# A change to a kernel

A Trainium2 kernel in raw Bass. Each change is traced through the code before it is run; then its result is given, and at the end why.

## The inputs

From the reference program:

~~~python
kernel_name = 'mk_adj_ffn_d1_adj_r2_494dba'
_drawn_inputs = setup_inputs
def setup_inputs(seed: int=0):
    np.random.seed(seed)
    _w = jnp.asarray
    def _rec_inputs():
        import jax
        import jax.numpy as jnp
        _gk = jax.random.key(seed)
        x = -0.0002928 + 1 * jax.random.normal(jax.random.fold_in(_gk, 1), (32, 256, 256), jnp.float32)
        _a = jax.random.bernoulli(jax.random.fold_in(_gk, 2), 0.0625, (32, 256, 256))
        adj = _a.astype(jnp.int32)
        return (x, adj)
    x, adj = _rec_inputs()
    def _L0_gnn_setup():
        import jax, jax.numpy as jnp
        import numpy as np
        NEG_SLOPE = 0.2
        key = jax.random.key(seed)
        k1, k2, k3, k4, k5 = jax.random.split(key, 5)
        B, N, H = (8, 512, 256)
        node_features = jax.random.normal(k1, (B, N, H), dtype=jnp.float32)
        adjacency_matrix = jax.random.randint(k2, (B, N, N), 0, 2, dtype=jnp.int32)
        scale = 1.0 / np.sqrt(2 * H)
        attn_w_src = jax.random.uniform(k3, (H,), jnp.float32, -scale, scale)
        attn_w_dst = jax.random.uniform(k4, (H,), jnp.float32, -scale, scale)
        attn_b = jax.random.uniform(k5, (1,), jnp.float32, -scale, scale)
        return {'node_features': node_features, 'adjacency_matrix': adjacency_matrix, 'attn_w_src': attn_w_src, 'attn_w_dst': attn_w_dst, 'attn_b': attn_b}
    _L0_gnn_all = _L0_gnn_setup()
    _L0_gnn_in = {k: v for k, v in _L0_gnn_all.items() if k in ('attn_w_src', 'attn_w_dst', 'attn_b')}
    del _L0_gnn_all
    def _L0_ffn_setup():
        import jax, jax.numpy as jnp
        import numpy as np
        H = 256
        FF = 4 * H
        E = 8
        K = 2
        B, S = (4, 2048)
        key = jax.random.key(seed)
        ks = jax.random.split(key, 4)
        s = 0.02
        return {'x': jax.random.normal(ks[0], (B, S, H), dtype=jnp.float32), 'Wg': jax.random.normal(ks[1], (H, E), dtype=jnp.float32) * s, 'bg': jnp.zeros((E,), dtype=jnp.float32), 'W1': jax.random.normal(ks[2], (E, H, FF), dtype=jnp.float32) * s, 'b1': jnp.zeros((E, FF), dtype=jnp.float32), 'W2': jax.random.normal(ks[3], (E, FF, H), dtype=jnp.float32) * s, 'b2': jnp.zeros((E, H), dtype=jnp.float32)}
    _L0_ffn_all = _L0_ffn_setup()
    _L0_ffn_in = {k: v for k, v in _L0_ffn_all.items() if k in ('Wg', 'bg', 'W1', 'b1', 'W2', 'b2')}
    del _L0_ffn_all
    return {'x': x, 'adj': adj, 'L0_gnn_attn_w_src': _L0_gnn_in['attn_w_src'], 'L0_gnn_attn_w_dst': _L0_gnn_in['attn_w_dst'], 'L0_gnn_attn_b': _L0_gnn_in['attn_b'], 'L0_ffn_Wg': _L0_ffn_in['Wg'], 'L0_ffn_bg': _L0_ffn_in['bg'], 'L0_ffn_W1': _L0_ffn_in['W1'], 'L0_ffn_b1': _L0_ffn_in['b1'], 'L0_ffn_W2': _L0_ffn_in['W2'], 'L0_ffn_b2': _L0_ffn_in['b2']}
def setup_inputs(seed=0):
    import zlib
    import numpy as np
    out = dict(_drawn_inputs(seed))
    spreads = {'L0_ffn_bg': (0.0, 0.1), 'L0_ffn_b1': (0.0, 0.35), 'L0_ffn_b2': (0.0, 0.1)}
    factors = {}
    for name, (base, spread) in spreads.items():
        noise = np.random.default_rng([zlib.crc32(name.encode()), seed]).standard_normal(out[name].shape)
        drawn = base * np.exp(spread * noise) if base else spread * noise
        out[name] = jnp.asarray(drawn.astype(out[name].dtype))
    for name, factor in factors.items():
        out[name] = (out[name] * factor).astype(out[name].dtype)
    return out
~~~

## The kernel

This version passes the check below. Parts that the changes do not touch are left out, as marked.

~~~python
from contextlib import ExitStack
import concourse.bass as bass
from concourse import mybir
F32 = mybir.dt.float32
F16 = mybir.dt.float16
BF16 = mybir.dt.bfloat16
I32 = mybir.dt.int32
ALU = mybir.AluOpType
ACT = mybir.ActivationFunctionType
AX = mybir.AxisListType
P = 128
GRAPHS = 32
N = 256
H = 256
E = 8
FF = 1024
RB = N // P
KT = H // P
FT = FF // P
TOKENS = GRAPHS * N
TRASH = P
TILE = 256
SUB = TILE // P
TILES = (2 * TOKENS) // TILE + E - 1
REGION = TOKENS + TILE
NULL_BASE = E * REGION
WORDS = H + 4
EPS = 1e-5
SLOPE = 0.2
BIG = 1e30
WSCALE = 256.0
U = 8
BATCH = 4
COLS = BATCH * RB
HALF = KT * FF
STAGES = 45
class At:
    def __init__(self, unit, m, o):
        self.unit, self.m, self.o = unit, m, o
        self.i = unit * m + o
    def back(self, n):
        return At(self.unit, self.m, self.o - n)
    def slot(self, n):
        return self.o % n
    def turn(self, n):
        return (self.unit // n) * self.m + self.o // n
    def within(self, n):
        return not isinstance(self.i, int) or 0 <= self.i < n
    def past(self, n):
        return not isinstance(self.i, int) or self.i >= n
def capped(value, n):
    return min(value, n) if isinstance(value, int) else value
def build_gat_moe(nc, x, adj, w_src, w_dst, attn_b, w_gate, b_gate, w1, b1, w2, b2, out):
    rows = nc.dram_tensor("expert_rows", [NULL_BASE + TILE, WORDS], F32, kind="Internal").ap()
# ... lines 55 to 60 left out
    with ctx:
        def sb(name, shape, dt):
            return ctx.enter_context(nc.sbuf_tensor(name, shape, dt))[tuple(slice(0, n) for n in shape)]
        def sem(name):
            return ctx.enter_context(nc.semaphore(name))
        ctx.enter_context(nc.allow_non_contiguous_dma(reason="a few small vectors"))
        ctx.enter_context(nc.allow_low_precision(reason="places are whole numbers below 2^24"))
        W = sb("W", [P, E * 4 * HALF], F16)
# ... lines 69 to 88 left out
        rowbuf = row_region[:, :].rearrange("p (c w) -> p c w", w=WORDS)
# ... lines 90 to 109 left out
        before = sb("before", [P, P], BF16)
        minus_eye = sb("minus_eye", [P, RB, N], F32)
        rank = sb("rank", [P, COLS, E], F32)
# ... lines 113 to 133 left out
        ad = [sb(f"ad{i}", [P, RB, 2], F32) for i in range(2)]
        rmax = sb("rmax", [P, RB], F32)
        rz = sb("rz", [P, RB], F32)
        rm = sb("rm", [P, RB], F32)
        ebias = [sb(f"ebias{i}", [P, 2, RB], F32) for i in range(2)]
        rinv = sb("rinv", [P, RB], F32)
        lg = sb("lg", [P, COLS, E], F32)
        lg2 = sb("lg2", [P, COLS, E], F32)
        hit = sb("hit", [P, COLS, E], F32)
        first = sb("first", [P, COLS, E], F32)
        second = sb("second", [P, COLS, E], F32)
        top1 = sb("top1", [P, COLS], F32)
        top2 = sb("top2", [P, COLS], F32)
        rank1 = sb("rank1", [P, COLS], F32)
        rank2 = sb("rank2", [P, COLS], F32)
        sel = sb("sel", [P, COLS, E], BF16)
        gate_e = sb("gate_e", [P, COLS], F32)
        gate_w1 = sb("gate_w1", [P, COLS], F32)
        slot_f = sb("slot_f", [P, COLS, E], F32)
        slot_s = sb("slot_s", [P, COLS, E], F32)
        slot_1 = sb("slot_1", [P, 2 * COLS], I32)
        slot_2 = sb("slot_2", [P, 2 * COLS], I32)
        free_at = sb("free_at", [P, E], F32)
# ... lines 157 to 161 left out
        past = e1_both[:, 0:TILES * (E + 1)].rearrange("p (t e) -> p t e", e=E + 1)
# ... lines 163 to 168 left out
        bank = [ctx.enter_context(nc.psum_tensor(f"bank{i}", [P, 512], F32)) for i in range(4)]
        o_ps = ctx.enter_context(nc.psum_tensor("o_ps", [P, RB, 512], F32))
        bank += [None, None] + [ctx.enter_context(nc.psum_tensor(f"bank{i}", [P, 512], F32)) for i in (6, 7)]
        nfT_ps = bank[0][:, :].rearrange("p (k n) -> p k n", k=KT)
        s_ps = bank[1][:, :].rearrange("p (r n) -> p r n", r=RB)
        probsT_ps = bank[2][:, :].rearrange("p (j n) -> p j n", j=RB)
        xnT_ps = bank[6][:, :].rearrange("p (k n) -> p k n", k=KT)
        small = bank[7]
        ad_ps = small[:, 0:RB * 2].rearrange("p (r a) -> p r a", r=RB)
        lg_ps = bank[3][:, 0:RB * E].rearrange("p (r e) -> p r e", r=RB)
        pre_ps = bank[3][:, 64:64 + COLS * E].rearrange("p (c e) -> p c e", c=COLS)
        tot_ps = bank[3][:, 128:128 + E]
        b1T_ps = small[:, 256:256 + E * FT]
# ... lines 182 to 205 left out
        ad_copied = sem("ad_copied")
        diag_ready = sem("diag_ready")
        mask_ready = sem("mask_ready")
        scores_ready = sem("scores_ready")
        rowmax_steps = sem("rowmax_steps")
        exp_ready = sem("exp_ready")
# ... lines 212 to 220 left out
        logits_copied = sem("logits_copied")
        choose_steps = sem("choose_steps")
        prefix_ready = sem("prefix_ready")
        gate_exp = sem("gate_exp")
        rows_free = sem("rows_free")
        place_steps = sem("place_steps")
# ... lines 227 to 245 left out
        def settle(eng, who):
            eng.sem_inc(passed[who], 1)
        CONSTS = 23
        CHOOSE = 13
        PLACE = 12
        PLAN = 18
        def ticks(eng, tick):
            for k in range(2 * U):
                tick(At(U, k // U, k % U))
            with eng.Fori(2, GRAPHS // U) as m:
                for k in range(U):
                    tick(At(U, m, k))
            for k in range(GRAPHS, STAGES):
                tick(At(U, k // U, k % U))
        SPLIT_STEPS = 2 * ((E - 2 + 1) // 2) + 1
        TURNS = (TILES - SPLIT_STEPS) // 2 - 1
# ... lines 262 to 270 left out
        def w_at(e, part):
            return (e * 4 + part) * HALF
# ... lines 273 to 314 left out
            def tick(k):
                store_x2(k.back(9))
                if not (isinstance(k.i, int) and k.i == 1):
                    load_adj(k.back(1))
                if not (isinstance(k.i, int) and k.i == 0):
                    load_x(k)
                if isinstance(k.i, int) and k.i == U - 1:
                    load_w(0)
                    load_w(1)
                    sp.wait_ge(vconst_done, 1)
                    sp.dma_start(out[TOKENS:TOKENS + TRASH, :], template[:, 0, 0:H]).then_inc(trash_zeroed, 16)
                if isinstance(k.i, int) and k.i == GRAPHS + 2:
                    sp.wait_ge(const_steps, CONSTS)
                    sp.dma_start(rows[NULL_BASE:NULL_BASE + TILE, :].rearrange("(s p) w -> p s w", p=P),
                                 template[:, :, :]).then_inc(padded, 16)
# ... lines 330 to 358 left out
        def _(pool):
            done = [0]
            def const(ins):
                done[0] += 1
                ins.then_inc(const_steps, 1)
                pool.wait_ge(const_steps, done[0])
# ... lines 365 to 399 left out
            def root1(g):
                if g.within(GRAPHS):
                    pool.wait_ge(stats1_steps, 4 * (g.i + 1))
                    if g.past(1):
                        pool.wait_ge(root1_steps, 2 * g.i)
                    settle(pool, "pool")
                    nc.gpsimd.tensor_tensor(var1[:, :], mv1[g.slot(2)][:, :, 1], eps[:, :], ALU.add)\
                        .then_inc(root1_steps, 1)
                    pool.wait_ge(root1_steps, 2 * g.i + 1)
                    if g.past(2):
                        pool.wait_ge(nf_ready, 2 * (g.i - 1))
                    settle(pool, "pool")
                    nc.gpsimd.tensor_tensor(rstd1[g.slot(2)][:, :], var1[:, :], minus_half[:, :], ALU.pow)\
                        .then_inc(root1_steps, 1)
# ... lines 414 to 427 left out
            def scatter(g):
                if g.within(GRAPHS):
                    pool.wait_ge(xn_ready, 2 * (g.i + 1))
                    pool.wait_ge(place_steps, PLACE * (g.turn(BATCH) + 1))
                    settle(pool, "pool")
                    for r in range(RB):
                        c = RB * g.slot(8) + r
                        for places in (slot_1, slot_2):
                            nc.gpsimd.indirect_dma_start(rows, bass.IndirectOffsetOnAxis(ap=places[:, c:c + 1], axis=0),
                                                         rowbuf[:, c, :], None).then_inc(scatter_done[g.slot(8)], 16)
            def free(g):
                if g.within(GRAPHS):
                    pool.wait_ge(scatter_done[g.slot(8)], 64 * (g.turn(8) + 1))
                    pool.sem_inc(rows_free, 1)
            def tick(k):
                scatter(k.back(13))
                root1(k)
                root2(k.back(5))
                free(k.back(13))
            pool.sem_inc(rows_free, 8)
            ticks(pool, tick)
            for i, s in enumerate(x2_stored):
# ... lines 450 to 470 left out
        def _(sc):
            nc_act = nc.scalar.activation
            def exps(g):
                if g.within(GRAPHS):
                    sc.wait_ge(rowmax_steps, 5 * (g.i + 1))
                    if g.past(2):
                        sc.wait_ge(probs_turned, g.i - 1)
                    for r in range(RB):
                        nc_act(e1[g.slot(2)][:, r, :], s_ps[:, r, :], ACT.Exp,
                               bias=ebias[g.slot(2)][:, 0, r:r + 1]).then_inc(exp_ready, 1)
                        nc_act(e2[g.slot(2)][:, r, :], s_ps[:, r, :], ACT.Exp,
                               bias=ebias[g.slot(2)][:, 1, r:r + 1], scale=SLOPE).then_inc(exp_ready, 1)
            def normalise(g):
                if g.within(GRAPHS):
                    sc.wait_ge(shift1_ready, g.i + 1)
                    if g.past(4):
                        sc.wait_ge(attn_ready, g.i - 3)
                    p = g.slot(2)
                    for r in range(RB):
                        nc_act(nf[g.slot(4)][:, r, 0:H], xb[g.slot(8)][:, r, :], ACT.Identity,
                               bias=shift1[p][:, r:r + 1], scale=rstd1[p][:, r:r + 1]).then_inc(nf_ready, 1)
            def copy_nfT(g):
                if g.within(GRAPHS):
                    sc.wait_ge(nfT_ready, g.i + 1)
                    if g.past(2):
                        sc.wait_ge(ad_ready, g.i - 1)
                    nc_act(nfT[g.slot(2)], nfT_ps, ACT.Copy).then_inc(nfT_copied, 1)
            def copy_probsT(g):
                if g.within(GRAPHS):
                    sc.wait_ge(probs_turned, g.i + 1)
                    if g.past(2):
                        sc.wait_ge(attn_ready, g.i - 1)
                    nc_act(probsT[g.slot(2)], probsT_ps, ACT.Copy).then_inc(probsT_ready, 1)
            def normalise2(g):
                if g.within(GRAPHS):
                    sc.wait_ge(shift2_ready, g.i + 1)
                    sc.wait_ge(rows_free, g.i + 1)
                    p = g.slot(2)
                    for r in range(RB):
                        nc_act(rowbuf[:, RB * g.slot(8) + r, 0:H], x2[g.slot(4)][:, r, :], ACT.Identity,
                               bias=shift2[p][:, r:r + 1], scale=rstd2[p][:, r:r + 1]).then_inc(xn_ready, 1)
            def copy_xnT(g):
                if g.within(GRAPHS):
                    sc.wait_ge(xnT_ready, g.i + 1)
                    if g.past(2):
                        sc.wait_ge(logits_ready, g.i - 1)
                    nc_act(xnT[g.slot(2)], xnT_ps, ACT.Copy).then_inc(xnT_copied, 1)
            def gate(b):
                sc.wait_ge(choose_steps, CHOOSE * (b + 1))
                nc_act(gate_e[:, :], gate_e[:, :], ACT.Exp).then_inc(gate_exp, 1)
            def split_hi(q):
                sc.wait_ge(w_in[q % 2], 16 * (q // 2 + 1))
# ... lines 523 to 526 left out
                a = w_at(q // 2, 2 * (q % 2))
                nc_act(W[:, a:a + HALF], stage[q % 2][:, :], ACT.Copy, scale=WSCALE).then_inc(w_hi, 1)
            def tick(k):
                normalise2(k.back(6))
                normalise(k.back(1))
                exps(k.back(3))
                copy_probsT(k.back(4))
                copy_nfT(k.back(1))
                copy_xnT(k.back(6))
                b = k.back(11)
                if k.o % BATCH == 3 and b.within(GRAPHS):
                    gate(b.turn(BATCH))
            sc.wait_ge(const_steps, 3)
            nc_act(gate_e[:, 0:1], ones[:, 0:1], ACT.Exp).then_inc(passed["act"], 1)
            sc.wait_ge(passed["act"], 1)
            ticks(sc, tick)
# ... lines 543 to 584 left out
        def _(dve):
# ... lines 586 to 595 left out
            def stats1(g):
                if g.within(GRAPHS):
                    dve.wait_ge(x_in[g.slot(8)], 16 * (g.turn(8) + 1))
                    if g.past(1):
                        dve.wait_ge(stats1_steps, 4 * g.i)
                    for r in range(RB):
                        v.bn_stats(stat1[:, r, :], xb[g.slot(8)][:, r, :]).then_inc(stats1_steps, 1)
                    dve.wait_ge(stats1_steps, 4 * g.i + 2)
                    if g.past(2):
                        dve.wait_ge(shift1_ready, g.i - 1)
                    settle(dve, "dve")
                    for r in range(RB):
                        v.bn_aggr(mv1[g.slot(2)][:, r, :], stat1[:, r, :]).then_inc(stats1_steps, 1)
            def stats2(g):
                if g.within(GRAPHS):
                    dve.wait_ge(x2_steps, 3 * (g.i + 1))
                    if g.past(1):
                        dve.wait_ge(stats2_steps, 4 * g.i)
                    for r in range(RB):
                        v.bn_stats(stat2[:, r, :], x2[g.slot(4)][:, r, :]).then_inc(stats2_steps, 1)
                    dve.wait_ge(stats2_steps, 4 * g.i + 2)
                    if g.past(2):
                        dve.wait_ge(shift2_ready, g.i - 1)
                    settle(dve, "dve")
                    for r in range(RB):
                        v.bn_aggr(mv2[g.slot(2)][:, r, :], stat2[:, r, :]).then_inc(stats2_steps, 1)
            def shifts1(g):
                if g.within(GRAPHS):
                    dve.wait_ge(root1_steps, 2 * (g.i + 1))
                    if g.past(2):
                        dve.wait_ge(nf_ready, 2 * (g.i - 1))
                    p = g.slot(2)
                    v.scalar_tensor_tensor(out=shift1[p][:, :], in0=mv1[p][:, :, 0], scalar=-1.0, in1=rstd1[p][:, :],
                                           op0=ALU.mult, op1=ALU.mult).then_inc(shift1_ready, 1)
            def shifts2(g):
                if g.within(GRAPHS):
                    dve.wait_ge(root2_steps, 2 * (g.i + 1))
                    if g.past(2):
                        dve.wait_ge(xn_ready, 2 * (g.i - 1))
                    p = g.slot(2)
                    v.scalar_tensor_tensor(out=shift2[p][:, :], in0=mv2[p][:, :, 0], scalar=-1.0, in1=rstd2[p][:, :],
                                           op0=ALU.mult, op1=ALU.mult).then_inc(shift2_ready, 1)
            def mask(g):
                if g.within(GRAPHS):
                    dve.wait_ge(adj_in[g.slot(4)], 16 * (g.turn(4) + 1))
                    if g.past(2):
                        dve.wait_ge(scores_ready, g.i - 1)
                    v.tensor_tensor(noedge[g.slot(2)], adjb[g.slot(4)], minus_eye[:, :, :], ALU.is_equal)\
                        .then_inc(mask_ready, 1)
            def copy_ad(g):
                if g.within(GRAPHS):
                    dve.wait_ge(ad_ready, g.i + 1)
                    v.tensor_tensor(ad[g.slot(2)][:, :, :], ad_ps, ad_bias[:, :, :], ALU.add).then_inc(ad_copied, 1)
            def spread(g):
                if g.within(GRAPHS):
                    dve.wait_ge(ad_copied, g.i + 1)
                    if g.past(2):
                        dve.wait_ge(scores_ready, g.i - 1)
                    v.tensor_tensor(diag[g.slot(2)], ident[:, :].unsqueeze(1).to_broadcast((P, RB, P)),
                                    ad[g.slot(2)][:, :, 1:2].to_broadcast((P, RB, P)), ALU.mult)\
                        .then_inc(diag_ready, 1)
            def row_max(g):
                if not g.within(GRAPHS):
                    return
                n = [0]
                def link(ins):
                    n[0] += 1
                    ins.then_inc(rowmax_steps, 1)
                    dve.wait_ge(rowmax_steps, 5 * g.i + n[0])
                a = ad[g.slot(2)][:, :, 0]
                dve.wait_ge(ad_copied, g.i + 1)
                dve.wait_ge(scores_ready, g.i + 1)
                link(v.tensor_reduce(rmax[:, :], s_ps, AX.X, ALU.max))
                link(v.tensor_tensor(rz[:, :], rmax[:, :], a, ALU.add))
                link(v.scalar_tensor_tensor(out=rm[:, :], in0=rz[:, :], scalar=SLOPE, in1=rz[:, :],
                                            op0=ALU.mult, op1=ALU.max))
                if g.past(2):
                    dve.wait_ge(exp_ready, 4 * (g.i - 1))
                link(v.tensor_tensor(ebias[g.slot(2)][:, 0, :], a, rm[:, :], ALU.subtract))
                link(v.scalar_tensor_tensor(out=ebias[g.slot(2)][:, 1, :], in0=a, scalar=SLOPE, in1=rm[:, :],
                                            op0=ALU.mult, op1=ALU.subtract))
            def join(g):
                if g.within(GRAPHS):
                    dve.wait_ge(exp_ready, 4 * (g.i + 1))
                    p = g.slot(2)
                    v.tensor_tensor(e1[p], e1[p], e2[p], ALU.max).then_inc(probs_ready, 1)
            def residual(g):
                if g.within(GRAPHS):
                    dve.wait_ge(attn_ready, g.i + 1)
                    if g.past(1):
                        dve.wait_ge(x2_steps, 3 * g.i)
                    v.reciprocal(rinv[:, :], o_ps[:, :, H]).then_inc(x2_steps, 1)
                    dve.wait_ge(x2_steps, 3 * g.i + 1)
                    if g.past(4):
                        dve.wait_ge(x2_stored[g.slot(4)], 16 * g.turn(4))
                    if g.past(4):
                        dve.wait_ge(xn_ready, 2 * (g.i - 3))
                    for r in range(RB):
                        v.scalar_tensor_tensor(out=x2[g.slot(4)][:, r, :], in0=o_ps[:, r, 0:H], scalar=rinv[:, r:r + 1],
                                               in1=xb[g.slot(8)][:, r, :], op0=ALU.mult, op1=ALU.add)\
                            .then_inc(x2_steps, 1)
            def copy_logits(g):
                if g.within(GRAPHS):
                    dve.wait_ge(logits_ready, g.i + 1)
                    c = RB * g.slot(BATCH)
                    v.tensor_tensor(lg[:, c:c + RB, :], lg_ps, bg_sb[:, :, :], ALU.add).then_inc(logits_copied, 1)
            def over_experts(a):
                return a.unsqueeze(2).to_broadcast((P, COLS, E))
            def choose(b):
                n = [0]
                def link(ins):
                    n[0] += 1
                    ins.then_inc(choose_steps, 1)
                    dve.wait_ge(choose_steps, CHOOSE * b + n[0])
                dve.wait_ge(logits_copied, BATCH * (b + 1))
                link(v.tensor_reduce(top1[:, :], lg[:, :, :], AX.X, ALU.max))
                link(v.tensor_tensor(hit[:, :, :], lg[:, :, :], over_experts(top1[:, :]), ALU.is_equal))
                link(v.tensor_tensor(hit[:, :, :], hit[:, :, :], rank[:, :, :], ALU.mult))
                link(v.tensor_reduce(rank1[:, :], hit[:, :, :], AX.X, ALU.max))
                link(v.tensor_tensor(first[:, :, :], rank[:, :, :], over_experts(rank1[:, :]), ALU.is_equal))
                link(v.scalar_tensor_tensor(out=lg2[:, :, :].rearrange("p c e -> p (c e)"),
                                            in0=first[:, :, :].rearrange("p c e -> p (c e)"), scalar=-BIG,
                                            in1=lg[:, :, :].rearrange("p c e -> p (c e)"),
                                            op0=ALU.mult, op1=ALU.add))
                link(v.tensor_reduce(top2[:, :], lg2[:, :, :], AX.X, ALU.max))
                link(v.tensor_tensor(hit[:, :, :], lg2[:, :, :], over_experts(top2[:, :]), ALU.is_equal))
                link(v.tensor_tensor(hit[:, :, :], hit[:, :, :], rank[:, :, :], ALU.mult))
                link(v.tensor_reduce(rank2[:, :], hit[:, :, :], AX.X, ALU.max))
                link(v.tensor_tensor(second[:, :, :], rank[:, :, :], over_experts(rank2[:, :]), ALU.is_equal))
                link(v.tensor_tensor(sel[:, :, :], first[:, :, :], second[:, :, :], ALU.add))
                link(v.tensor_tensor(gate_e[:, :], top2[:, :], top1[:, :], ALU.subtract))
                assert n[0] == CHOOSE, n
            def place(b, half):
                n = [0]
                def link(ins):
                    n[0] += 1
                    ins.then_inc(place_steps, 1)
                    dve.wait_ge(place_steps, PLACE * b + n[0])
                mine = slice(half * COLS, (half + 1) * COLS)
                dve.wait_ge(gate_exp, b + 1)
                dve.wait_ge(prefix_ready, b + 1)
                link(v.tensor_tensor(slot_f[:, :, :], pre_ps, free_at[:, :].unsqueeze(1).to_broadcast((P, COLS, E)),
                                     ALU.add))
                link(v.tensor_tensor(free_at[:, :], tot_ps, free_at[:, :], ALU.add))
                link(v.tensor_tensor(slot_s[:, :, :], slot_f[:, :, :], first[:, :, :], ALU.mult))
                link(v.tensor_reduce(slot_1[:, mine], slot_s[:, :, :], AX.X, ALU.add))
                link(v.tensor_tensor(slot_s[:, :, :], slot_f[:, :, :], second[:, :, :], ALU.mult))
                link(v.tensor_reduce(slot_2[:, mine], slot_s[:, :, :], AX.X, ALU.add))
                link(v.tensor_copy(rowbuf[:, mine, H + 3], rank1[:, :]))
                link(v.tensor_scalar(gate_w1[:, :], gate_e[:, :], 1.0, None, ALU.add))
                link(v.reciprocal(gate_w1[:, :], gate_w1[:, :]))
                link(v.tensor_tensor(rowbuf[:, mine, H + 1], gate_e[:, :], gate_w1[:, :], ALU.mult))
                link(v.tensor_tensor(rowbuf[:, mine, H + 2], gate_w1[:, :], rowbuf[:, mine, H + 1], ALU.subtract))
                link(v.tensor_scalar(rowbuf[:, mine, H].bitcast(I32), rowbuf[:, mine, H].bitcast(I32),
                                     2 * BATCH * N, None, ALU.add))
                assert n[0] == PLACE, n
            def tick(k):
                shifts2(k.back(6))
                shifts1(k.back(1))
                row_max(k.back(3))
                copy_ad(k.back(2))
                spread(k.back(2))
                b = k.back(12)
                if k.o % BATCH == 0 and b.within(GRAPHS):
                    place(b.turn(BATCH), (b.o // BATCH) % 2)
                copy_logits(k.back(7))
                residual(k.back(5))
                stats2(k.back(5))
                stats1(k)
                mask(k.back(1))
                join(k.back(3))
                b = k.back(10)
                if k.o % BATCH == 2 and b.within(GRAPHS):
                    choose(b.turn(BATCH))
            ticks(dve, tick)
            n = [0]
            def link(ins):
                n[0] += 1
                ins.then_inc(plan_steps, 1)
                dve.wait_ge(plan_steps, n[0])
            def over_tiles(a, width):
                return a.unsqueeze(1).to_broadcast((P, TILES, width))
# ... lines 778 to 858 left out
        def _(pe):
# ... lines 860 to 863 left out
            def turn_nf(g):
                if g.within(GRAPHS):
                    pe.wait_ge(nf_ready, 2 * (g.i + 1))
                    if g.past(1):
                        pe.wait_ge(nfT_copied, g.i)
                    for r in range(RB):
                        for k in range(KT):
                            ins = tp(nfT_ps[:, k, r * P:(r + 1) * P], nf[g.slot(4)][:, r, k * P:(k + 1) * P],
                                     ident[:, :])
                    ins.then_inc(nfT_ready, 1)
            def attend(g):
                if g.within(GRAPHS):
                    pe.wait_ge(probsT_ready, g.i + 1)
                    if g.past(1):
                        pe.wait_ge(x2_steps, 3 * g.i)
                    for r in range(RB):
                        for j in range(RB):
                            ins = mm(o_ps[:, r, 0:H + 1], probsT[g.slot(2)][:, j, r * P:(r + 1) * P],
                                     nf[g.slot(4)][:, j, 0:H + 1], start=(j == 0), stop=(j == RB - 1))
                    ins.then_inc(attn_ready, 1)
            def node_scores(g):
                if g.within(GRAPHS):
                    pe.wait_ge(nfT_copied, g.i + 1)
                    if g.past(1):
                        pe.wait_ge(ad_copied, g.i)
                    for r in range(RB):
                        for k in range(KT):
                            ins = mm(ad_ps[:, r, :], nfT[g.slot(2)][:, k, r * P:(r + 1) * P], w_sd[:, k, :],
                                     start=(k == 0), stop=(k == KT - 1))
                    ins.then_inc(ad_ready, 1)
            def edge_scores(g):
                if g.within(GRAPHS):
                    pe.wait_ge(diag_ready, g.i + 1)
                    pe.wait_ge(mask_ready, g.i + 1)
                    if g.past(1):
                        pe.wait_ge(exp_ready, 4 * g.i)
                    for j in range(RB):
                        mm(s_ps[:, :, j * P:(j + 1) * P], ones[:, :],
                           diag[g.slot(2)][:, j, :].unsqueeze(1).to_broadcast((P, RB, P)), start=(j == 0), stop=False)
                    mm(s_ps, minus_big[:, :], noedge[g.slot(2)], start=False, stop=True).then_inc(scores_ready, 1)
            def turn_probs(g):
                if g.within(GRAPHS):
                    pe.wait_ge(probs_ready, g.i + 1)
                    if g.past(1):
                        pe.wait_ge(probsT_ready, g.i)
                    for r in range(RB):
                        for j in range(RB):
                            ins = tp(probsT_ps[:, j, r * P:(r + 1) * P], e1[g.slot(2)][:, r, j * P:(j + 1) * P],
                                     ident[:, :])
                    ins.then_inc(probs_turned, 1)
            def turn_xn(g):
                if g.within(GRAPHS):
                    pe.wait_ge(xn_ready, 2 * (g.i + 1))
                    if g.past(1):
                        pe.wait_ge(xnT_copied, g.i)
                    for r in range(RB):
                        for k in range(KT):
                            ins = tp(xnT_ps[:, k, r * P:(r + 1) * P],
                                     rowbuf[:, RB * g.slot(8) + r, k * P:(k + 1) * P], ident[:, :])
                    ins.then_inc(xnT_ready, 1)
            def gate_logits(g):
                if g.within(GRAPHS):
                    pe.wait_ge(xnT_copied, g.i + 1)
                    if g.past(1):
                        pe.wait_ge(logits_copied, g.i)
                    if g.o % BATCH == 1 and g.past(4):
                        pe.wait_ge(place_steps, PLACE * g.turn(BATCH))
                    for r in range(RB):
                        for k in range(KT):
                            ins = mm(lg_ps[:, r, :], xnT[g.slot(2)][:, k, r * P:(r + 1) * P], wg_sb[:, k, :],
                                     start=(k == 0), stop=(k == KT - 1))
                    ins.then_inc(logits_ready, 1)
            def count(b):
                pe.wait_ge(logits_copied, capped(BATCH * b + BATCH + 1, GRAPHS))
                pe.wait_ge(choose_steps, CHOOSE * b + 12)
                mm(pre_ps, before[:, :], sel[:, :, :], start=True, stop=False)
                for c in range(COLS - 1):
                    mm(pre_ps[:, c + 1:COLS, :], ones_bf[:, :],
                       sel[:, c:c + 1, :].to_broadcast((P, COLS - 1 - c, E)), start=False, stop=(c == COLS - 2))
                for c in range(COLS):
                    ins = mm(tot_ps, ones_bf[:, :], sel[:, c, :], start=(c == 0), stop=(c == COLS - 1))
                ins.then_inc(prefix_ready, 1)
            def tick(k):
                attend(k.back(5))
                node_scores(k.back(2))
                gate_logits(k.back(7))
                turn_probs(k.back(4))
                turn_nf(k.back(1))
                turn_xn(k.back(6))
                edge_scores(k.back(2))
                b = k.back(11)
                if k.o % BATCH == 3 and b.within(GRAPHS):
                    count(b.turn(BATCH))
            ticks(pe, tick)
            def turn_x(t):
                if t.within(TILES):
                    pe.wait_ge(xr_in[t.slot(2)], 16 * (t.turn(2) + 1))
                    if t.past(1):
                        pe.wait_ge(xT_lo, t.i)
                    for s in range(SUB):
                        for k in range(KT):
                            ins = tp(xT_ps[:, k, s * P:(s + 1) * P], xr[t.slot(2)][:, s, k * P:(k + 1) * P],
                                     ident[:, :])
                    ins.then_inc(xT_ready, 1)
# ... lines 968 to 1004 left out
            def step(t):
                hidden(t)
                turn_x(t.back(-1))
                result(t.back(1))
            steps(pe, step)
_INS = ["x", "adj", "L0_gnn_attn_w_src", "L0_gnn_attn_w_dst", "L0_gnn_attn_b", "L0_ffn_Wg", "L0_ffn_bg",
        "L0_ffn_W1", "L0_ffn_b1", "L0_ffn_W2", "L0_ffn_b2"]
def kernel(**inputs):
# ... lines 1013 to 1018 left out
    for name in _INS:
        a = _np.ascontiguousarray(inputs[name])
        arrays[f"in_{name}_dram"] = a
        args.append(nc.dram_tensor(f"in_{name}_dram", a.shape, _mybir.dt.from_np(a.dtype), kind="ExternalInput").ap())
    out = nc.dram_tensor("out_0_dram", (TOKENS + TRASH, H), F32, kind="ExternalOutput").ap()
# ... lines 1024 to 1027 left out
~~~

## The check

Each version is built for the chip and then run in the instruction-level simulator with its race detector on. The run must end, and the outputs must be finite and agree with the reference within bounds. A version can fail by a data race, a semaphore race, a deadlock, NaN or inf, wrong values, a read of memory that it has not written, or a refusal by the build. The simulator fills memory that was never written with NaN and refuses most reads of bytes that still belong to an earlier tile.

## Change 1, to the kernel above

~~~diff
--- before.py
+++ after.py
@@ -150,7 +150,7 @@
         gate_e = sb("gate_e", [P, COLS], F32)
         gate_w1 = sb("gate_w1", [P, COLS], F32)
         slot_f = sb("slot_f", [P, COLS, E], F32)
-        slot_s = sb("slot_s", [P, COLS, E], F32)
+        slot_s = [sb(f"slot_s{i}", [P, COLS, E], F32) for i in range(2)]
         slot_1 = sb("slot_1", [P, 2 * COLS], I32)
         slot_2 = sb("slot_2", [P, 2 * COLS], I32)
         free_at = sb("free_at", [P, E], F32)
@@ -175,7 +175,7 @@
         xnT_ps = bank[6][:, :].rearrange("p (k n) -> p k n", k=KT)
         small = bank[7]
         ad_ps = small[:, 0:RB * 2].rearrange("p (r a) -> p r a", r=RB)
-        lg_ps = bank[3][:, 0:RB * E].rearrange("p (r e) -> p r e", r=RB)
+        lg_ps = small[:, 16:16 + RB * E].rearrange("p (r e) -> p r e", r=RB)
         pre_ps = bank[3][:, 64:64 + COLS * E].rearrange("p (c e) -> p c e", c=COLS)
         tot_ps = bank[3][:, 128:128 + E]
         b1T_ps = small[:, 256:256 + E * FT]
@@ -436,14 +436,14 @@
                             nc.gpsimd.indirect_dma_start(rows, bass.IndirectOffsetOnAxis(ap=places[:, c:c + 1], axis=0),
                                                          rowbuf[:, c, :], None).then_inc(scatter_done[g.slot(8)], 16)
             def free(g):
-                if g.within(GRAPHS):
+                if g.within(GRAPHS - 8):
                     pool.wait_ge(scatter_done[g.slot(8)], 64 * (g.turn(8) + 1))
                     pool.sem_inc(rows_free, 1)
             def tick(k):
+                free(k.back(14))
                 scatter(k.back(13))
                 root1(k)
                 root2(k.back(5))
-                free(k.back(13))
             pool.sem_inc(rows_free, 8)
             ticks(pool, tick)
             for i, s in enumerate(x2_stored):
@@ -527,15 +527,15 @@
                 a = w_at(q // 2, 2 * (q % 2))
                 nc_act(W[:, a:a + HALF], stage[q % 2][:, :], ACT.Copy, scale=WSCALE).then_inc(w_hi, 1)
             def tick(k):
+                exps(k.back(3))
                 normalise2(k.back(6))
                 normalise(k.back(1))
-                exps(k.back(3))
+                b = k.back(12)
+                if k.o % BATCH == 0 and b.within(GRAPHS):
+                    gate(b.turn(BATCH))
                 copy_probsT(k.back(4))
                 copy_nfT(k.back(1))
                 copy_xnT(k.back(6))
-                b = k.back(11)
-                if k.o % BATCH == 3 and b.within(GRAPHS):
-                    gate(b.turn(BATCH))
             sc.wait_ge(const_steps, 3)
             nc_act(gate_e[:, 0:1], ones[:, 0:1], ACT.Exp).then_inc(passed["act"], 1)
             sc.wait_ge(passed["act"], 1)
@@ -600,6 +600,7 @@
                         dve.wait_ge(stats1_steps, 4 * g.i)
                     for r in range(RB):
                         v.bn_stats(stat1[:, r, :], xb[g.slot(8)][:, r, :]).then_inc(stats1_steps, 1)
+                    yield
                     dve.wait_ge(stats1_steps, 4 * g.i + 2)
                     if g.past(2):
                         dve.wait_ge(shift1_ready, g.i - 1)
@@ -613,6 +614,7 @@
                         dve.wait_ge(stats2_steps, 4 * g.i)
                     for r in range(RB):
                         v.bn_stats(stat2[:, r, :], x2[g.slot(4)][:, r, :]).then_inc(stats2_steps, 1)
+                    yield
                     dve.wait_ge(stats2_steps, 4 * g.i + 2)
                     if g.past(2):
                         dve.wait_ge(shift2_ready, g.i - 1)
@@ -655,25 +657,27 @@
                                     ad[g.slot(2)][:, :, 1:2].to_broadcast((P, RB, P)), ALU.mult)\
                         .then_inc(diag_ready, 1)
             def row_max(g):
-                if not g.within(GRAPHS):
-                    return
-                n = [0]
-                def link(ins):
-                    n[0] += 1
-                    ins.then_inc(rowmax_steps, 1)
-                    dve.wait_ge(rowmax_steps, 5 * g.i + n[0])
-                a = ad[g.slot(2)][:, :, 0]
-                dve.wait_ge(ad_copied, g.i + 1)
-                dve.wait_ge(scores_ready, g.i + 1)
-                link(v.tensor_reduce(rmax[:, :], s_ps, AX.X, ALU.max))
-                link(v.tensor_tensor(rz[:, :], rmax[:, :], a, ALU.add))
-                link(v.scalar_tensor_tensor(out=rm[:, :], in0=rz[:, :], scalar=SLOPE, in1=rz[:, :],
-                                            op0=ALU.mult, op1=ALU.max))
-                if g.past(2):
-                    dve.wait_ge(exp_ready, 4 * (g.i - 1))
-                link(v.tensor_tensor(ebias[g.slot(2)][:, 0, :], a, rm[:, :], ALU.subtract))
-                link(v.scalar_tensor_tensor(out=ebias[g.slot(2)][:, 1, :], in0=a, scalar=SLOPE, in1=rm[:, :],
-                                            op0=ALU.mult, op1=ALU.subtract))
+                if g.within(GRAPHS):
+                    a = ad[g.slot(2)][:, :, 0]
+                    done = 5 * g.i
+                    dve.wait_ge(ad_copied, g.i + 1)
+                    dve.wait_ge(scores_ready, g.i + 1)
+                    v.tensor_reduce(rmax[:, :], s_ps, AX.X, ALU.max).then_inc(rowmax_steps, 1)
+                    yield
+                    dve.wait_ge(rowmax_steps, done + 1)
+                    v.tensor_tensor(rz[:, :], rmax[:, :], a, ALU.add).then_inc(rowmax_steps, 1)
+                    yield
+                    dve.wait_ge(rowmax_steps, done + 2)
+                    v.scalar_tensor_tensor(out=rm[:, :], in0=rz[:, :], scalar=SLOPE, in1=rz[:, :],
+                                           op0=ALU.mult, op1=ALU.max).then_inc(rowmax_steps, 1)
+                    yield
+                    dve.wait_ge(rowmax_steps, done + 3)
+                    if g.past(2):
+                        dve.wait_ge(exp_ready, 4 * (g.i - 1))
+                    v.tensor_tensor(ebias[g.slot(2)][:, 0, :], a, rm[:, :], ALU.subtract)\
+                        .then_inc(rowmax_steps, 1)
+                    v.scalar_tensor_tensor(out=ebias[g.slot(2)][:, 1, :], in0=a, scalar=SLOPE, in1=rm[:, :],
+                                           op0=ALU.mult, op1=ALU.subtract).then_inc(rowmax_steps, 1)
             def join(g):
                 if g.within(GRAPHS):
                     dve.wait_ge(exp_ready, 4 * (g.i + 1))
@@ -685,10 +689,10 @@
                     if g.past(1):
                         dve.wait_ge(x2_steps, 3 * g.i)
                     v.reciprocal(rinv[:, :], o_ps[:, :, H]).then_inc(x2_steps, 1)
+                    yield
                     dve.wait_ge(x2_steps, 3 * g.i + 1)
                     if g.past(4):
                         dve.wait_ge(x2_stored[g.slot(4)], 16 * g.turn(4))
-                    if g.past(4):
                         dve.wait_ge(xn_ready, 2 * (g.i - 3))
                     for r in range(RB):
                         v.scalar_tensor_tensor(out=x2[g.slot(4)][:, r, :], in0=o_ps[:, r, 0:H], scalar=rinv[:, r:r + 1],
@@ -702,71 +706,120 @@
             def over_experts(a):
                 return a.unsqueeze(2).to_broadcast((P, COLS, E))
             def choose(b):
-                n = [0]
-                def link(ins):
-                    n[0] += 1
-                    ins.then_inc(choose_steps, 1)
-                    dve.wait_ge(choose_steps, CHOOSE * b + n[0])
+                flat = lambda t: t[:, :, :].rearrange("p c e -> p (c e)")
+                done = CHOOSE * b
                 dve.wait_ge(logits_copied, BATCH * (b + 1))
-                link(v.tensor_reduce(top1[:, :], lg[:, :, :], AX.X, ALU.max))
-                link(v.tensor_tensor(hit[:, :, :], lg[:, :, :], over_experts(top1[:, :]), ALU.is_equal))
-                link(v.tensor_tensor(hit[:, :, :], hit[:, :, :], rank[:, :, :], ALU.mult))
-                link(v.tensor_reduce(rank1[:, :], hit[:, :, :], AX.X, ALU.max))
-                link(v.tensor_tensor(first[:, :, :], rank[:, :, :], over_experts(rank1[:, :]), ALU.is_equal))
-                link(v.scalar_tensor_tensor(out=lg2[:, :, :].rearrange("p c e -> p (c e)"),
-                                            in0=first[:, :, :].rearrange("p c e -> p (c e)"), scalar=-BIG,
-                                            in1=lg[:, :, :].rearrange("p c e -> p (c e)"),
-                                            op0=ALU.mult, op1=ALU.add))
-                link(v.tensor_reduce(top2[:, :], lg2[:, :, :], AX.X, ALU.max))
-                link(v.tensor_tensor(hit[:, :, :], lg2[:, :, :], over_experts(top2[:, :]), ALU.is_equal))
-                link(v.tensor_tensor(hit[:, :, :], hit[:, :, :], rank[:, :, :], ALU.mult))
-                link(v.tensor_reduce(rank2[:, :], hit[:, :, :], AX.X, ALU.max))
-                link(v.tensor_tensor(second[:, :, :], rank[:, :, :], over_experts(rank2[:, :]), ALU.is_equal))
-                link(v.tensor_tensor(sel[:, :, :], first[:, :, :], second[:, :, :], ALU.add))
-                link(v.tensor_tensor(gate_e[:, :], top2[:, :], top1[:, :], ALU.subtract))
-                assert n[0] == CHOOSE, n
+                v.tensor_reduce(top1[:, :], lg[:, :, :], AX.X, ALU.max).then_inc(choose_steps, 1)
+                yield
+                dve.wait_ge(choose_steps, done + 1)
+                v.tensor_tensor(hit[:, :, :], lg[:, :, :], over_experts(top1[:, :]), ALU.is_equal)\
+                    .then_inc(choose_steps, 1)
+                yield
+                dve.wait_ge(choose_steps, done + 2)
+                v.tensor_tensor(hit[:, :, :], hit[:, :, :], rank[:, :, :], ALU.mult).then_inc(choose_steps, 1)
+                yield
+                dve.wait_ge(choose_steps, done + 3)
+                v.tensor_reduce(rank1[:, :], hit[:, :, :], AX.X, ALU.max).then_inc(choose_steps, 1)
+                yield
+                dve.wait_ge(choose_steps, done + 4)
+                v.tensor_tensor(first[:, :, :], rank[:, :, :], over_experts(rank1[:, :]), ALU.is_equal)\
+                    .then_inc(choose_steps, 1)
+                yield
+                dve.wait_ge(choose_steps, done + 5)
+                v.scalar_tensor_tensor(out=flat(lg2), in0=flat(first), scalar=-BIG, in1=flat(lg),
+                                       op0=ALU.mult, op1=ALU.add).then_inc(choose_steps, 1)
+                yield
+                dve.wait_ge(choose_steps, done + 6)
+                v.tensor_reduce(top2[:, :], lg2[:, :, :], AX.X, ALU.max).then_inc(choose_steps, 1)
+                yield
+                dve.wait_ge(choose_steps, done + 7)
+                v.tensor_tensor(hit[:, :, :], lg2[:, :, :], over_experts(top2[:, :]), ALU.is_equal)\
+                    .then_inc(choose_steps, 1)
+                yield
+                dve.wait_ge(choose_steps, done + 8)
+                v.tensor_tensor(hit[:, :, :], hit[:, :, :], rank[:, :, :], ALU.mult).then_inc(choose_steps, 1)
+                yield
+                dve.wait_ge(choose_steps, done + 9)
+                v.tensor_reduce(rank2[:, :], hit[:, :, :], AX.X, ALU.max).then_inc(choose_steps, 1)
+                yield
+                dve.wait_ge(choose_steps, done + 10)
+                v.tensor_tensor(second[:, :, :], rank[:, :, :], over_experts(rank2[:, :]), ALU.is_equal)\
+                    .then_inc(choose_steps, 1)
+                v.tensor_tensor(gate_e[:, :], top2[:, :], top1[:, :], ALU.subtract).then_inc(choose_steps, 1)
+                yield
+                dve.wait_ge(choose_steps, done + 12)
+                v.tensor_tensor(sel[:, :, :], first[:, :, :], second[:, :, :], ALU.add).then_inc(choose_steps, 1)
             def place(b, half):
-                n = [0]
-                def link(ins):
-                    n[0] += 1
-                    ins.then_inc(place_steps, 1)
-                    dve.wait_ge(place_steps, PLACE * b + n[0])
                 mine = slice(half * COLS, (half + 1) * COLS)
+                done = PLACE * b
+                def after(n):
+                    dve.wait_ge(place_steps, done + n)
+                dve.wait_ge(prefix_ready, b + 1)
+                dve.wait_ge(choose_steps, CHOOSE * (b + 1))
+                v.tensor_tensor(slot_f[:, :, :], pre_ps, free_at[:, :].unsqueeze(1).to_broadcast((P, COLS, E)),
+                                ALU.add).then_inc(place_steps, 1)
                 dve.wait_ge(gate_exp, b + 1)
-                dve.wait_ge(prefix_ready, b + 1)
-                link(v.tensor_tensor(slot_f[:, :, :], pre_ps, free_at[:, :].unsqueeze(1).to_broadcast((P, COLS, E)),
-                                     ALU.add))
-                link(v.tensor_tensor(free_at[:, :], tot_ps, free_at[:, :], ALU.add))
-                link(v.tensor_tensor(slot_s[:, :, :], slot_f[:, :, :], first[:, :, :], ALU.mult))
-                link(v.tensor_reduce(slot_1[:, mine], slot_s[:, :, :], AX.X, ALU.add))
-                link(v.tensor_tensor(slot_s[:, :, :], slot_f[:, :, :], second[:, :, :], ALU.mult))
-                link(v.tensor_reduce(slot_2[:, mine], slot_s[:, :, :], AX.X, ALU.add))
-                link(v.tensor_copy(rowbuf[:, mine, H + 3], rank1[:, :]))
-                link(v.tensor_scalar(gate_w1[:, :], gate_e[:, :], 1.0, None, ALU.add))
-                link(v.reciprocal(gate_w1[:, :], gate_w1[:, :]))
-                link(v.tensor_tensor(rowbuf[:, mine, H + 1], gate_e[:, :], gate_w1[:, :], ALU.mult))
-                link(v.tensor_tensor(rowbuf[:, mine, H + 2], gate_w1[:, :], rowbuf[:, mine, H + 1], ALU.subtract))
-                link(v.tensor_scalar(rowbuf[:, mine, H].bitcast(I32), rowbuf[:, mine, H].bitcast(I32),
-                                     2 * BATCH * N, None, ALU.add))
-                assert n[0] == PLACE, n
+                v.tensor_scalar(gate_w1[:, :], gate_e[:, :], 1.0, None, ALU.add).then_inc(place_steps, 1)
+                after(1)
+                v.tensor_tensor(slot_s[0][:, :, :], slot_f[:, :, :], first[:, :, :], ALU.mult)\
+                    .then_inc(place_steps, 1)
+                v.tensor_tensor(slot_s[1][:, :, :], slot_f[:, :, :], second[:, :, :], ALU.mult)\
+                    .then_inc(place_steps, 1)
+                after(2)
+                v.reciprocal(gate_w1[:, :], gate_w1[:, :]).then_inc(place_steps, 1)
+                after(4)
+                v.tensor_reduce(slot_1[:, mine], slot_s[0][:, :, :], AX.X, ALU.add).then_inc(place_steps, 1)
+                v.tensor_reduce(slot_2[:, mine], slot_s[1][:, :, :], AX.X, ALU.add).then_inc(place_steps, 1)
+                after(5)
+                v.tensor_tensor(rowbuf[:, mine, H + 1], gate_e[:, :], gate_w1[:, :], ALU.mult)\
+                    .then_inc(place_steps, 1)
+                v.tensor_tensor(free_at[:, :], tot_ps, free_at[:, :], ALU.add).then_inc(place_steps, 1)
+                v.tensor_copy(rowbuf[:, mine, H + 3], rank1[:, :]).then_inc(place_steps, 1)
+                v.tensor_scalar(rowbuf[:, mine, H].bitcast(I32), rowbuf[:, mine, H].bitcast(I32),
+                                2 * BATCH * N, None, ALU.add).then_inc(place_steps, 1)
+                after(8)
+                v.tensor_tensor(rowbuf[:, mine, H + 2], gate_w1[:, :], rowbuf[:, mine, H + 1], ALU.subtract)\
+                    .then_inc(place_steps, 1)
+                after(PLACE)
+            def go_on(steps):
+                next(steps, None)
             def tick(k):
+                b = k.back(11)
+                choice = choose(b.turn(BATCH)) if k.o % BATCH == 3 and b.within(GRAPHS) else iter(())
+                peak, first_norm = row_max(k.back(3)), stats1(k)
+                second_norm, sum_up_x2 = stats2(k.back(5)), residual(k.back(5))
+                copy_logits(k.back(8))
+                go_on(peak)
+                go_on(choice)
+                go_on(first_norm)
+                go_on(choice)
+                go_on(peak)
                 shifts2(k.back(6))
                 shifts1(k.back(1))
-                row_max(k.back(3))
+                go_on(peak)
+                go_on(choice)
+                go_on(first_norm)
+                go_on(peak)
+                go_on(choice)
                 copy_ad(k.back(2))
+                go_on(sum_up_x2)
+                go_on(choice)
                 spread(k.back(2))
+                go_on(choice)
+                go_on(sum_up_x2)
+                go_on(choice)
+                mask(k.back(1))
+                go_on(choice)
+                go_on(second_norm)
+                go_on(choice)
+                join(k.back(3))
+                go_on(choice)
+                go_on(second_norm)
+                for _ in choice:
+                    pass
                 b = k.back(12)
                 if k.o % BATCH == 0 and b.within(GRAPHS):
                     place(b.turn(BATCH), (b.o // BATCH) % 2)
-                copy_logits(k.back(7))
-                residual(k.back(5))
-                stats2(k.back(5))
-                stats1(k)
-                mask(k.back(1))
-                join(k.back(3))
-                b = k.back(10)
-                if k.o % BATCH == 2 and b.within(GRAPHS):
-                    choose(b.turn(BATCH))
             ticks(dve, tick)
             n = [0]
             def link(ins):
@@ -886,6 +939,8 @@
                     pe.wait_ge(nfT_copied, g.i + 1)
                     if g.past(1):
                         pe.wait_ge(ad_copied, g.i)
+                    if g.past(6):
+                        pe.wait_ge(logits_copied, g.i - 5)
                     for r in range(RB):
                         for k in range(KT):
                             ins = mm(ad_ps[:, r, :], nfT[g.slot(2)][:, k, r * P:(r + 1) * P], w_sd[:, k, :],
@@ -924,18 +979,16 @@
             def gate_logits(g):
                 if g.within(GRAPHS):
                     pe.wait_ge(xnT_copied, g.i + 1)
+                    pe.wait_ge(ad_copied, capped(g.i + 6, GRAPHS))
                     if g.past(1):
                         pe.wait_ge(logits_copied, g.i)
-                    if g.o % BATCH == 1 and g.past(4):
-                        pe.wait_ge(place_steps, PLACE * g.turn(BATCH))
                     for r in range(RB):
                         for k in range(KT):
                             ins = mm(lg_ps[:, r, :], xnT[g.slot(2)][:, k, r * P:(r + 1) * P], wg_sb[:, k, :],
                                      start=(k == 0), stop=(k == KT - 1))
                     ins.then_inc(logits_ready, 1)
             def count(b):
-                pe.wait_ge(logits_copied, capped(BATCH * b + BATCH + 1, GRAPHS))
-                pe.wait_ge(choose_steps, CHOOSE * b + 12)
+                pe.wait_ge(choose_steps, CHOOSE * (b + 1))
                 mm(pre_ps, before[:, :], sel[:, :, :], start=True, stop=False)
                 for c in range(COLS - 1):
                     mm(pre_ps[:, c + 1:COLS, :], ones_bf[:, :],
@@ -946,14 +999,14 @@
             def tick(k):
                 attend(k.back(5))
                 node_scores(k.back(2))
-                gate_logits(k.back(7))
                 turn_probs(k.back(4))
                 turn_nf(k.back(1))
+                edge_scores(k.back(2))
                 turn_xn(k.back(6))
-                edge_scores(k.back(2))
-                b = k.back(11)
-                if k.o % BATCH == 3 and b.within(GRAPHS):
+                b = k.back(12)
+                if k.o % BATCH == 0 and b.within(GRAPHS):
                     count(b.turn(BATCH))
+                gate_logits(k.back(7))
             ticks(pe, tick)
             def turn_x(t):
                 if t.within(TILES):
~~~

### Trace

1. Hunks in order.
- `slot_s` becomes two [P, 64] F32 buffers.
- `lg_ps` moves from bank 3 to bank 7 (columns 16..31), beside `ad_ps` (0..3) and `b1T_ps` (256..319).
- Pool: `free` uses `within(GRAPHS - 8)`, `back(14)`, first in the tick.
- ACT: `exps` goes first; `gate` moves to `back(12)`, `k.o % 4 == 0`.
- DVE: `stats1`, `stats2`, `row_max`, `residual`, `choose` become generators; `place` is reordered; the tick interleaves them; `copy_logits` at `back(8)`, `choose` at `back(11)`.
- PE: `node_scores` waits `logits_copied`, `gate_logits` waits `ad_copied`; its `place_steps` wait goes; `count` waits CHOOSE * (b + 1), at `back(12)`; the order changes.

2. `slot_s` grows by 64 * 4 = 256 bytes per partition; small. Printed uses all index `slot_s[0]` or `slot_s[1]`. Parts of the plan are left out, so uses there are unseen.

3. Does each generator run to its end in its tick? `row_max` has 4 segments and `go_on(peak)` occurs 4 times. `stats1`, `stats2` and `residual` have 2 each, with 2 calls each. `choose` has 12 segments; `for _ in choice` exhausts it. The second `go_on(sum_up_x2)` precedes the first `go_on(second_norm)`, so `x2_steps >= 3(g+1)` can be met. Nothing is dropped.

4. `row_max` counts: 1, 2, 3, then 4 and 5 together; 5 per graph. Waits done+1, +2, +3 precede each dependent read. `rm` is rewritten at step 3 of g+1 after a wait for 5(g+1)+2, which includes both readers of g. `ebias` keeps its `exp_ready, 4 * (g.i - 1)`. Does `copy_ad` overwrite `ad` under the last reads? In tick k it writes slot (k-2)%2 while row_max(k-3) uses the other; the next reuse follows waits that include 5(g+1). Closed.

5. `choose`: 13 increments. `second` is 11, `gate_e` 12; `wait done + 12` precedes `sel`, 13. The first unwaited pair writes different buffers. Ticks: k=11 gives b.i=0, turn 2+(3-11)//4=0; copy_logits(3) is issued first in that tick, and `logits_copied >= 4` holds. Middle: k=19, m=2, o=3: 4-2=2. Last: k=39, batch 7, copy_logits(31) in the same tick. At k=12 copy_logits(4) overwrites `lg` columns 0..1; choose(0) read them by step 6, whose completion was waited. Closed.

6. `place` by number: slot_f 1, gate_w1 2, slot_s[0] 3, slot_s[1] 4, reciprocal 5, slot_1 6, slot_2 7, H+1 8, free_at 9, H+3 10, H 11, H+2 12. That equals PLACE. `after(1)` precedes the slot_s products, `after(2)` the reciprocal, `after(4)` the reductions, `after(5)` the H+1 product, `after(8)` its reader. `free_at` is written at 9, while its reader at 1 was waited. `gate_exp` is waited before `gate_e` is read, and `choose_steps` before `first` and `second`. Last, `after(PLACE)` drains all before choose(b+1) rewrites `first`, `rank1` or `gate_e`. All increments come from the strict FIFO Vector engine, so a threshold below the in-flight count names the earlier instructions.

7. Can place(b) overwrite rows or slots still read by scatter DMAs of batch b-2? choose(b) needs logits of graph 4b+3, hence its normalise2, hence `rows_free >= 4b+4`: initial 8 plus free(0..4b-5). Graph 4b-5 is the last of batch b-2, and `free` waited `64 * (g.turn(8) + 1)`. Closed.

8. `free`: k=14 gives slot 0, turn 1+(6-14)//8=0. k=14,15 free 0 and 1; the loop m=2,3 frees 2..17, where symbolic `within` is true and correct; the tail k=32..37 frees 18..23. Total 8+24=32, and normalise2(31) needs 32. Does something later need 40? The pool lines after the tick loop are partly left out, and no printed wait asks more. The final eight scatters' waits are likewise unseen.

9. Bank 7: can PE write while DVE reads? PE tick T issues node_scores(T-2), after gate_logits(T-8) of tick T-1. It waits `logits_copied >= T-7`, so the copy of graph T-8 is complete. First case T=8, g=6, wait 1; at T=7 no logits exist yet. gate_logits(T-7) waits `ad_copied >= T-1`, the copy of graph T-2, the latest node_scores. T=7: wait 6. T=33: g=26, wait 32; later capped to 32. In the loop g+6 is at most 30, so the symbolic uncapped value is right. Its own `logits_copied >= g` covers the previous logits. Closed.

10. `has_written`: a start matmul clears the whole bank. The ad groups and logits groups run consecutively on PE and each is finished before another starts, so nothing open loses its bits. Closed. `b1T_ps` code is unseen; `ad_ps` already shares this bank from tick 2, and count(7) waits choose(7), after the last logits copy.

11. Bank 3 now holds `pre_ps` and `tot_ps` in the printed recurrence. count(b+1) waits 13(b+2), which DVE reaches only after place(b) with `after(PLACE)`. The removed `place_steps` wait in `gate_logits` kept `lg_ps` writes off `place`'s reads of bank 3; with `lg_ps` in bank 7 it is not needed for that. `sel` is rewritten in tick 4b+15, after place(b) waited `prefix_ready`, so its PE reads are done. The old count wait on a fifth logits copy only guarded bank 3.

12. Deadlock, tick k. DVE starts with copy_logits(k-8), from PE tick k-1, which needs copy_ad(k-3) of DVE tick k-1 and ACT tick k-2. row_max(k-3) needs scores of PE tick k-1. Shifts need pool tick k-1. ACT exps(k-3) then runs. normalise2(k-6) needs shifts2(k-6) of this tick and free(k-14), whose scatter was issued in pool tick k-1; its place came no later than DVE tick k-2. PE attend and node_scores need ACT tick k-1 and the DVE first copy; copy_ad, then spread, follow. edge_scores needs spread and exps; turn_xn needs normalise2. No edge points back.

13. Batch tick 12: ACT gate(0) and PE count(0) need choose(0), DVE tick 11. place(0) is last in DVE tick 12, needing gate and count. Before count, PE needs spread(10) and normalise2(6), both earlier in the tick. Last: k=40, batch 7; scatter(31) is at k=44 = STAGES-1. What if stats1(k), now early, waits for load_x(k)? Its reuse wait is left out; its data consumer residual(k-8) is three ticks back, so no printed cycle forms.

14. ACT `exps` first: `probs_turned >= g-1` comes from PE tick k-1 and covers e1 and, through join, e2. `gate_e` was preset by ACT before the loop and is rewritten only after the logits chain. Closed.

15. Nothing open remains in printed lines. The riskiest access is `lg_ps` in bank 7; `pe.wait_ge(logits_copied, g.i - 5)` and `pe.wait_ge(ad_copied, capped(g.i + 6, GRAPHS))` close it. The residual risk is unseen uses of `rows_free` and `slot_s`. The forecast is a pass.

Verdict before the run: it passes the check (chance of passing: 86 in 100).

### Result

The version passed the check.

## Why change 1 passed

A near version failed with a data race:

~~~text
RaceCondition: Single-core race (core 0)
READ(sel) without proper synchronization with prior op WRITE(sel) which is DVE instruction #928, but this READ is only synchronized with DVE instructions through #927.
Prior Instruction I-5565 : DVE TensorTensor wait:S[choose_steps]>=103 out=[dt.bfloat16@sel_set:[[64, 128], [1, 64]]] in=[dt.float32@first_set:[[64, 128], [1, 64]], dt.float32@second_set:[[64, 128], [1, 64]]] op=AluOpType.add  update:S[choose_steps]++1
[cut]
~~~

From that version to this one:

~~~diff
--- before.py
+++ after.py
@@ -989,5 +989,5 @@
                     ins.then_inc(logits_ready, 1)
             def count(b):
-                pe.wait_ge(choose_steps, CHOOSE * b + 12)
+                pe.wait_ge(choose_steps, CHOOSE * (b + 1))
                 mm(pre_ps, before[:, :], sel[:, :, :], start=True, stop=False)
                 for c in range(COLS - 1):
~~~

The easiest place to break is the hand-over of `sel` from `choose` on DVE to `count` on PE. The new `choose` swaps its last two results. `gate_e` now makes the twelfth increment of `choose_steps`, and `sel`, behind `dve.wait_ge(choose_steps, done + 12)`, makes the thirteenth. In the old kernel `sel` was twelfth, so `CHOOSE * b + 12` covered it there. This version waits for `CHOOSE * (b + 1)`, the thirteenth, before `mm(pre_ps, before[:, :], sel[:, :, :], ...)`.

The near version differs only in that wait. Its message names the write of `sel` as I-5565, DVE #928, itself waiting for `choose_steps` >= 103. Since 103 = 13 * 7 + 12, this is batch 7. A PE wait for 103 is met as soon as `gate_e` is done, so the read is ordered only through #927, and the add into `sel` may still be running. Waiting for 104 orders it.

The rule comes from the code's increment order and the message: where nothing else orders the read after the write, the awaited count must include the increment of the producer or of a later compute instruction on its engine.

The shared bank 7 is held by `pe.wait_ge(logits_copied, g.i - 5)` and `pe.wait_ge(ad_copied, capped(g.i + 6, GRAPHS))`. Removing either was not run.

On a chip. No chip run of this version is shown, and a pass in the simulator leaves that open.

The trace in hindsight. The forecast was right. Step 5 decided it with "`wait done + 12` precedes `sel`, 13", together with the new count wait listed in step 1. The trace never joined the two into a closed read of `sel` for `count(b)`: step 11 used the wait for bank 3 and closed the rewrite of `sel` through the `prefix_ready` wait in `place(b)`, and step 15 ranked bank 7 as riskiest. Steps 2, 8, 10 and 13 leaned partly on left-out code: other uses of `slot_s`, the final pool waits, `b1T_ps` and `load_x`. The pass settles those doubts for the simulator.

To carry over. When a reordering moves a result to a later increment of a counting semaphore, recount every other engine's wait on that semaphore against the increment of the exact buffer it reads.
